# A change to a kernel

A Trainium2 kernel in raw Bass. Each change is traced through the code before it is run; then its result is given, and at the end why.

## The inputs

From the reference program:

~~~python
kernel_name = 'mk_vit_tower_cls_d1_tok_img2048_r4_cd61d4'
~~~

The reference program's inputs, by name, type and shape:

~~~text
x: float32 [16, 256, 64, 2]
cls_tok: float32 [1, 1, 512]
L0_tok_log_dt: float32 [256]
L0_tok_B_ri: float32 [256, 64, 2]
L0_tok_inv_A_real: float32 [256, 64]
L0_tok_A_imag: float32 [256, 64]
L0_attn_gamma: float32 [512]
L0_attn_beta: float32 [512]
L0_attn_W_in: float32 [512, 384]
L0_attn_b_in: float32 [384]
L0_attn_W_out: float32 [128, 512]
L0_attn_b_out: float32 [512]
L0_attn_W_skip: float32 [512, 512]
L0_attn_b_skip: float32 [512]
L0_ffn_gate_w: float32 [512, 8]
L0_ffn_w_gate: float32 [8, 512, 352]
L0_ffn_w_up: float32 [8, 512, 352]
L0_ffn_w_down: float32 [8, 352, 512]
L0_ffn_sw_gate: float32 [512, 704]
L0_ffn_sw_up: float32 [512, 704]
L0_ffn_sw_down: float32 [704, 512]
~~~

## The kernel

This version passes the check below. Parts that the changes do not touch are left out, as marked.

~~~python
import concourse.bass as bass
from concourse import mybir
from contextlib import ExitStack
F32 = mybir.dt.float32
F16 = mybir.dt.float16
I32 = mybir.dt.int32
ALU = mybir.AluOpType
ACT = mybir.ActivationFunctionType
AX = mybir.AxisListType
P = 128
B, T, N, D = 16, 256, 64, 512
S = 128
E, H = 8, 352
HS = 2 * H
EPS = 1e-5
KD = D // P
J = T // 2
NB = 8
NA = D // NB
TC = 16
JC = TC // 2
NCH = T // TC
TOK = B * TC
TILES = 1 + 2 * NCH
SHM = 5
SHT = HS - SHM * P
KH = (H + P - 1) // P
HK = [min(P, H - i * P) for i in range(KH)]
SW, SX, SY = 64.0, 256.0, 4.0
SXW = 1.0 / (SX * SW)
CAP = ((B * T + 1 + P - 1) // P + 1) * P
NSLOT = (2 * (B * T + 1) + E * (P - 1)) // P
ZERO = E * CAP
ZT = NSLOT - 2 * (B * T + 1) // P
DUMP = ZERO + ZT * P
NR = DUMP + 2 * P
# ... lines 37 to 39 left out
XW = 2 * D + 32
UNROLL = 8
PER_POOL, PER_DVE = 1, 49
def at_least(eng, sem, value):
    if isinstance(value, int) and value <= 0:
        return
    eng.wait_ge(sem, value)
def apart(eng, sem):
    eng.sem_inc(sem, 1)
class Region:
    def __init__(self, ap):
        self.ap, self.at = ap, 0
    def take(self, shape, dt):
        n = (1 if dt == F16 else 2)
        for d in shape[1:]:
            n *= d
        v = self.ap[:, self.at:self.at + n]
        self.at += n
        if dt != F16:
            v = v.bitcast(dt)
        names = "abcde"[:len(shape) - 1]
        if len(names) > 1:
            v = v.rearrange("p (" + " ".join(names) + ") -> p " + " ".join(names), **dict(zip(names, shape[1:])))
        return v
class Chain:
    def __init__(self, eng, sem):
        self.eng, self.sem, self.n = eng, sem, 0
# ... lines 67 to 72 left out
    def do(self, ins):
        ins.then_inc(self.sem, 1)
        self.n += 1
    def sync(self):
        self.eng.wait_ge(self.sem, self.value())
    def link(self, ins):
        self.do(ins)
        self.sync()
# ... lines 81 to 87 left out
def vit_tower(nc, x, cls_tok, log_dt, b_ri, inv_a_real, a_imag, gamma, beta, w_in, b_in, w_out, b_out,
              w_skip, b_skip, gate_w, w_gate, w_up, w_down, sw_gate, sw_up, sw_down, out):
    top = ExitStack()
    def sem(name):
        return top.enter_context(nc.semaphore(name))
    def sb_in(stack):
# ... lines 94 to 100 stand in the diff
        psum = [top.enter_context(nc.psum_tensor(f"bank{i}", [P, D], F32)) for i in range(8)]
        tok = keep("tok", [P, TILES], I32)
        run = keep("run", [P, E], F32)
        ident16 = keep("ident16", [P, P], F16)
        pcol = keep("pcol", [P, 1], F32)
        zrow = keep("zrow", [P, XW], F16)
        rev = keep("rev", [P, 2, E], F32)
        tbl = keep("tbl", [P, 5, NSLOT], I32)
        jn = keep("jn", [P, NSLOT], F32)
        jp = keep("jp", [P, NSLOT], F32)
        jf = keep("jf", [P, TILES], F32)
        ecap = keep("ecap", [P, E], F32)
# ... lines 113 to 118 stand in the diff
        sb = keep
        wsgu = high.take([P, KD, 2, 2 * HS], F16)
        wsd = high.take([P, SHM + 1, 2, D], F16)
        win = high.take([P, KD, 2, 3 * S], F16)
        wskip = high.take([P, KD, 2, D], F16)
# ... lines 124 to 147 left out
        with ExitStack() as ph0:
            t0 = sb_in(ph0)
# ... lines 150 to 167 left out
                   for h in range(2)]
            NST = len(st)
            io = t0("io", [P, 2, E], I32)
            pi = t0("pi", [P, 1], I32)
# ... lines 172 to 177 stand in the diff
            p_sc = sem("p_sc")
            st_hi = sem("st_hi")
            st_lo = sem("st_lo")
            p_act = sem("p_act")
            p_gp = sem("p_gp")
# ... lines 183 to 235 left out
            def _(sp):
# ... lines 237 to 247 left out
                sp.wait_ge(p_gp, 17)
                none = xs_d[ZERO:ZERO + ZT * P, :].bitcast(I32).rearrange("(z p) w -> p z w", p=P)
                sp.dma_start(none[:, :, 0:D], zrow[:].bitcast(I32)[:, 0:D].rearrange("p (o w) -> p o w", o=1).broadcast_to([P, ZT, D])).then_inc(p_z, 16)
                sp.dma_start(none[:, :, D:D + 16], zt[:]).then_inc(p_z, 16)
# ... lines 252 to 258 left out
            def _(gp):
                nc.gpsimd.memset(ident16[:], 0.0).then_inc(p_gp, 1)
                nc.gpsimd.memset(identf[:], 0.0).then_inc(p_gp, 1)
                nc.gpsimd.memset(tri[:], 1.0).then_inc(p_gp, 1)
                nc.gpsimd.memset(ones16[:], 1.0).then_inc(p_gp, 1)
                nc.gpsimd.memset(zrow[:], 0.0).then_inc(p_gp, 1)
                nc.gpsimd.memset(ones_row[:], 1.0).then_inc(p_gp, 1)
                gp.wait_ge(p_gp, 6)
                for m in (ident16, identf):
                    nc.gpsimd.affine_select(out=m[:], in_=m[:], compare_op=ALU.not_equal, fill=1.0, base=0,
                                            pattern=[[-1, P]], channel_multiplier=1).then_inc(p_gp, 1)
                nc.gpsimd.affine_select(out=tri[:], in_=tri[:], compare_op=ALU.is_gt, fill=0.0, base=0,
# ... lines 271 to 283 stand in the diff
                nc.scalar.activation(pw_[:, 0, 0:2], dtj[:], ACT.Exp).then_inc(p_act, 1)
                nc.scalar.activation(pw_[:, 1, :], aj[:, 0, :], ACT.Exp).then_inc(p_act, 1)
                nc.scalar.activation(gams[:], gam[:], ACT.Copy, scale=SW).then_inc(p_sc, 1)
# ... lines 287 to 293 left out
                for i, (kind, src, n) in enumerate(jobs):
                    act.wait_ge(st_in[i % NST], 16 * (i // NST + 1))
                    if kind == "win":
                        act.wait_ge(p_sc, 1)
                        for k in range(KD):
                            last = nc.scalar.activation(win[:, k, 0, :], staged(i)[:, k, :], ACT.Copy, scale=gams[:, k:k + 1])
                    else:
                        if kind == "d2":
                            nc.scalar.activation(wsd[0:SHT, SHM:SHM + 1, 0, :], staged(i), ACT.Copy, scale=SW)
                        last = nc.scalar.activation(half(kind, 0), staged(i), ACT.Copy, scale=SW)
                    last.then_inc(st_hi, 1)
# ... lines 305 to 311 left out
            def _(pe):
                pe.wait_ge(p_gp, 8)
                def turn(g):
# ... lines 315 to 317 left out
                    for c in range(4):
                        last = nc.tensor.transpose(psum[1 + g % 6][:, c * J:(c + 1) * J],
                                                   xj[:, c0 + c, :, r], identf[:])
                    last.then_inc(p_xt, 1)
                pe.wait_ge(p_ct, 1)
                for r in range(2):
                    last = nc.tensor.transpose(psum[0][:, r * J:(r + 1) * J], dj[:, r, :], identf[:])
                last.then_inc(p_tp, 1)
                pe.wait_ge(p_f, 1)
                for r in range(2):
                    last = nc.tensor.transpose(psum[7][:, r * J:(r + 1) * J], pw_[:, 12 + 2 * r, :], identf[:])
                last.then_inc(p_tp, 1)
# ... lines 330 to 335 left out
                for m in range(3):
                    for k in range(KD):
                        last = nc.tensor.matmul(psum[0][:, m:m + 1], st[0][:, k, m * S:(m + 1) * S],
                                                bet[:, k:k + 1], start=(k == 0), stop=(k == KD - 1))
                last.then_inc(p_cb, 1)
# ... lines 341 to 343 left out
            def _(v):
                ch = Chain(v, p_v)
                link = ch.link
                TT, TS, STT = nc.vector.tensor_tensor, nc.vector.tensor_scalar, nc.vector.scalar_tensor_tensor
                v.wait_ge(p_gp, 16)
# ... lines 349 to 402 left out
                def low_half(i):
                    kind = jobs[i][0]
                    v.wait_ge(st_hi, i + 1)
                    if kind == "win":
                        for k in range(KD):
                            last = STT(win[:, k, 1, :], staged(i)[:, k, :], gams[:, k:k + 1], win[:, k, 0, :], ALU.mult, ALU.subtract)
                    else:
                        last = STT(half(kind, 1), staged(i), SW, half(kind, 0), ALU.mult, ALU.subtract)
                    last.then_inc(st_lo, 1)
# ... lines 412 to 435 left out
                for i in range(2, 8):
                    low_half(i)
                link(TS(mask0[:], pcol[:], 0.0, None, ALU.is_equal))
# ... lines 439 to 444 stand in the diff
                link(TT(bo[:, 2, :], bo[:, 0, :], bo[:, 1, :], ALU.add))
                link(TS(brow[0:1, :], bo[:, 2, :], SW * SY, None, ALU.mult))
                link(STT(brow[32:33, :], bo[:, 2, :], SW * SY, brow[0:1, :], ALU.mult, ALU.subtract))
# ... lines 448 to 466 left out
        r_o = sb("r_o", [P, 2, D], F32)
# ... lines 468 to 490 left out
        yT = sb("yT", [P, 2, TOK], F16)
        sgs = sb("sgs", [P, 2, TOK], F32)
        gf = sb("gf", [P, 2, TOK], F32)
        tokens = Region(sb("tokens", [P, 4 * JC * NA], F16)[:])
        chosen = Region(tokens.ap)
# ... lines 496 to 502 stand in the diff
        ex = sb("ex", [P, 2, 2, E], F32)
        es = sb("es", [P, 2, 2], F32)
        er = sb("er", [P, 2], F32)
        wv = sb("wv", [P, 2], F32)
        rt = sb("rt", [P, 8, 2, E], F32)
        rm = sb("rm", [P, 8, 2], F32)
        m16 = sb("m16", [P, 2, E], F16)
        oh = sb("oh", [P, 2, 2, E], F32)
# ... lines 511 to 519 left out
        ext = [slots_in.take([P, 16], F32) for b in range(UNROLL)]
        BX = [psum[0], psum[3]]
        BU = [psum[1], psum[2]]
        BD, BS, BY, BG, BB = psum[3], psum[4], psum[5], psum[6], psum[7]
# ... lines 524 to 564 left out
        c_ro = sem("c_ro")
# ... lines 566 to 568 left out
        c_wl = sem("c_wl")
        c_wo = sem("c_wo")
        c_v = sem("c_v")
        c_p = sem("c_p")
# ... lines 573 to 579 stand in the diff
            body(-1)
            for k in range(LOOP0):
                body(k)
            with eng.Fori(LOOP0, LOOP1) as k:
# ... lines 584 to 591 left out
        htok = lambda k: not isinstance(k, int) or 1 <= k <= NCH
        rows_of = lambda k: (0 if isinstance(k, int) and k == 0 else k * 2 - 1)
        GB, UB, DB = psum[1], psum[2], psum[5]
        d_w = sem("d_w")
        d_tb = sem("d_tb")
# ... lines 597 to 602 stand in the diff
        d_gu = sem("d_gu")
        d_sg = sem("d_sg")
        d_gf = sem("d_gf")
        d_gh = sem("d_gh")
# ... lines 607 to 634 left out
        with nc.Block() as block:
            @block.sync
            def _(sp):
# ... lines 638 to 647 left out
                def store_unit(u):
                    dst = one(w16_d, u).rearrange("u p n -> (u p) n")
                    sp.dma_start(dst[:, 0:UG], hgu[:].rearrange("p k h n -> p (k h n)")).then_inc(c_wo, 16)
                    sp.dma_start(dst[:, UG:UW], hdn[:].rearrange("p k h n -> p (k h n)")).then_inc(c_wo, 16)
                def load(i, b):
                    row = sp.value_load(tbl[0:1, 1, bass.ds(i, 1)], min_val=0, max_val=NR - P)
                    sp.dma_start_transpose(xT[b][:].rearrange("p h k t -> p (h k) t"), xs_d[bass.ds(row, P), 0:2 * D]).then_inc(d_xl[b], 16)
                    sp.dma_start(ext[b][:].bitcast(I32), xs_d[bass.ds(row, P), 2 * D:XW].bitcast(I32)).then_inc(d_xl[b], 16)
                def body(k):
# ... lines 657 to 664 left out
                    elif k + 1 == 0:
                        sp.dma_start(hx[:, 0, :], cls_tok.rearrange("a b d -> (a b) d").broadcast_to([P, D])).then_inc(c_hx, 32)
                    if htok(k - 1):
                        sp.wait_ge(c_wl, k - 1)
                        store_unit(k - 2)
                    if htok(k):
# ... lines 671 to 680 stand in the diff
                        sp.wait_ge(d_tb, 1)
                        for b in range(2):
                            load(b, b)
# ... lines 684 to 697 stand in the diff
                def serve(i, b):
                    sp.wait_ge(d_gl, i + 1)
                    apart(sp, d_sps)
                    at_least(sp, d_dn, i - 3)
# ... lines 702 to 708 left out
                    if isinstance(i, int) and i < 2 * E and i % 2:
                        u = E + i // 2
                        sp.dma_start(wexp[:, u, :], w16_d[u]).then_inc(d_w, 16)
                sp.wait_ge(c_dn, (NCH + 1) * 2)
                sp.wait_ge(d_w, 16)
# ... lines 714 to 724 stand in the diff
                gp.wait_ge(c_cst, 1)
                def link(ins):
                    ch.link(ins)
                    apart(gp, c_sep)
                TT, TS = nc.gpsimd.tensor_tensor, nc.gpsimd.tensor_scalar
# ... lines 730 to 732 left out
                def body(k):
                    if has(k + 1):
                        n = k + 1
                        gp.wait_ge(c_st2, n + 1)
                        apart(gp, c_sep)
                        TT(inv2[:], var2[:], power[:], ALU.pow).then_inc(c_pw2, 1)
                    if has(k - 1):
                        n = k - 1
                        at_least(gp, c_sca, n * 64)
                        link(nc.gpsimd.tensor_copy(x3t[:, 0:tiles(n), E], tok[:, bass.ds(rows_of(n), tiles(n))]))
                        gp.wait_ge(c_sl, n + 1)
# ... lines 744 to 750 stand in the diff
                                nc.gpsimd.indirect_dma_start(
                                    out=xs_d.bitcast(I32), out_offset=bass.IndirectOffsetOnAxis(ap=sl[:, i, c:c + 1], axis=0),
                                    in_=x3w[:, i, :].bitcast(I32), in_offset=None,
                                ).then_inc(c_sca, 32 // tiles(n))
                    if has(k):
                        n, nt = k, tiles(k)
                        for i in range(nt):
                            gp.wait_ge(c_st3, n * 2 + (i + 1) * 2 // nt)
                            apart(gp, c_sep)
# ... lines 760 to 766 stand in the diff
                    gp.wait_ge(d_ld, i + 1)
                    at_least(gp, d_wv, i - 1)
                    nc.gpsimd.tensor_tensor(ex[:, b % 2, 0, :], base[:], ld[:, b % 2, :], ALU.pow).then_inc(d_ex, 1)
                def add_rows(i, b):
                    gp.wait_ge(d_ye, i + 1)
                    apart(gp, d_seg)
                    for h in range(2):
                        if isinstance(i, int) and i < 3:
                            at_least(gp, d_ys[h], (i + 1 - h) // 2 * 16)
                        else:
# ... lines 777 to 783 stand in the diff
                    if not isinstance(i, int) or i > 1:
                        add_rows(i - 2, (b - 2) % UNROLL)
                over_tiles(gp, combine)
# ... lines 787 to 789 left out
            def _(pe):
                MM = nc.tensor.matmul
                def split3(dst, stat_of, mov_of, steps):
                    last = None
                    parts = [(0, 0), (0, 1), (1, 0)]
                    for s_, step in enumerate(steps):
                        for a, b in parts:
                            last = MM(dst, stat_of(step, a), mov_of(step, b),
                                      start=(s_ == 0 and a + b == 0), stop=(s_ == len(steps) - 1 and a == 1))
                    return last
                def transposes(bank, rows):
                    for h in range(2):
                        for c in range(KD):
                            last = nc.tensor.transpose(bank[:].bitcast(F16)[:, (h * KD + c) * P:(h * KD + c + 1) * P],
                                                       rows[:, h, c * P:(c + 1) * P], ident16[:])
                    return last
                def features(k):
# ... lines 807 to 810 left out
                    for j in range(JC):
                        for f in range(2):
                            for t in range(2):
                                q = slice(t * N, (t + 1) * N)
                                last = MM(BU[t][:, j * NA:(j + 1) * NA], pp[q, f, j].rearrange("p b c -> p (b c)"),
                                          ea[q, f, j, :], start=(f == 0), stop=(f == 1))
                                if j == JC - 1 and f == 1:
                                    last.then_inc(c_tokm, 1)
                def rows3(n, i):
# ... lines 820 to 826 left out
                    transposes(BX[i], x3r[:, i]).then_inc(c_t3, 2 // tiles(n))
                def body(k):
                    if has(k - 1):
# ... lines 830 to 832 left out
                        for m in range(SHM + 1):
                            at_least(pe, c_gm, n * 6 + m - 1)
                            bank = BU[m % 2]
                            if m < SHM:
                                for g in range(2):
                                    c0 = g * SHM * P + m * P
                                    last = split3(bank[:, g * TOK:g * TOK + w], lambda s_, a: wsgu[:, s_, a, c0:c0 + P],
                                                  lambda s_, b: x3T[:, b, s_, 0:w], range(KD))
                            else:
                                last = split3(bank[:, 0:w], lambda s_, a: wsgu[:, s_, a, 2 * SHM * P:2 * HS],
                                              lambda s_, b: x3T[:, b, s_, 0:w], range(KD))
                            last.then_inc(c_up, 1)
# ... lines 845 to 849 left out
                    def project(i):
# ... lines 851 to 861 left out
                        MM(BY[:], ones_row[:], brow[:], start=False, stop=True).then_inc(c_out, 2 // tiles(n))
                    def shared_down(i):
# ... lines 864 to 872 left out
                        last = MM(BD[:], gT[SHT:P, SHM, 0, t], wsd[SHT:P, SHM, 1, :], start=False, stop=True)
                        last.then_inc(c_dn, 2 // tiles(n))
# ... lines 875 to 880 left out
                    if has(k + 1):
# ... lines 882 to 884 left out
                        at_least(pe, c_e3, n * 2 - 2)
                        at_least(pe, c_th, n)
                        for q in range(tiles(n)):
# ... lines 888 to 893 stand in the diff
                        features(k)
                    if has(k):
                        rows3(k, 0)
                    for m in range(3):
                        if has(k + 1):
# ... lines 899 to 901 left out
                            dst = (BG[:, 0:w], BB[:, 0:w], BG[:, TOK:TOK + w])[m]
                            last = split3(dst, lambda s_, a: win[:, s_, a, m * S:(m + 1) * S],
                                          lambda s_, b: x2T[:, b, s_, 0:w], range(KD))
                            if m == 2:
                                last.then_inc(c_gt, 1)
                        if m == 1 and has(k) and tiles(k) == 2:
                            rows3(k, 1)
                    if has(k):
                        n = k
                        pe.wait_ge(c_e3, (n + 1) * 2)
                        for i in range(tiles(n)):
                            t = slice(i * P, (i + 1) * P)
                            last = split3(BS[:, i * E:(i + 1) * E], lambda s_, a: x3T[:, a, s_, t],
                                          lambda s_, b: gw[:, s_, b, :], range(KD))
                        last.then_inc(c_rt, 1)
                pe.wait_ge(c_cst, 2)
                iterate(pe, body)
                def gate_up(i, b, unit):
                    pe.wait_ge(d_xl[b], xcount(i, b))
                    at_least(pe, d_gf, i)
                    for c in range(KD):
                        for a, w in ((0, 0), (0, 1), (1, 0)):
# ... lines 924 to 926 left out
                            last = MM(UB[:, 0:H], xT[b][:, a, c, :], wexp[:, u, o + H:o + 2 * H], start=s_, stop=e_)
                    last.then_inc(d_gu, 1)
                def down(i, b, unit):
                    pe.wait_ge(d_tr[b % 4], turns(i, b))
                    at_least(pe, d_ye, i)
                    for c in range(KH):
                        for a, w in ((0, 0), (0, 1), (1, 0)):
                            o = UG + (c * 2 + w) * (D // 2)
                            last = MM(DB[:], gT2[b % 4][0:HK[c], a, c, :], wexp[0:HK[c], bass.ds(unit, 2), o:o + D // 2],
                                      start=(c == 0 and a + w == 0), stop=(c == KH - 1 and a == 1))
                    last.then_inc(d_dn, 1)
# ... lines 938 to 949 left out
                pe.wait_ge(c_gm, (NCH + 1) * 6)
                pe.wait_ge(c_oev, (NCH + 1) * 2)
# ... lines 952 to 957 left out
            def _(act):
# ... lines 959 to 979 left out
                def body(k):
# ... lines 981 to 1011 left out
                    if has(k + 1):
                        n, nt = k + 1, tiles(k + 1)
                        at_least(act, c_out, (k + 1) * 2)
                        for i in range(nt):
                            act.wait_ge(c_t2, n * 2 + (i + 1) * 2 // nt)
                            A(x2T[:, :, :, i * P:(i + 1) * P].rearrange("p h k t -> p (h k) t"),
                              (psum[0], BG)[i][:].bitcast(F16).rearrange("p (c t) -> p c t", t=P), ACT.Copy).then_inc(c_e2, 2 // nt)
                    def rows_t(i):
                        nt = tiles(k)
                        act.wait_ge(c_t3, k * 2 + (i + 1) * 2 // nt)
                        A(x3T[:, :, :, i * P:(i + 1) * P].rearrange("p h k t -> p (h k) t"),
                          BX[i][:].bitcast(F16).rearrange("p (c t) -> p c t", t=P), ACT.Copy).then_inc(c_e3, 2 // nt)
# ... lines 1024 to 1040 left out
                    if has(k + 1):
# ... lines 1042 to 1045 left out
                        A(tc[:, 0:w], BG[:, TOK:TOK + w], ACT.Tanh, bias=cb[:, 2:3], scale=SXW).then_inc(c_th, 1)
                    if isinstance(k, int) and k == NCH - 1:
                        act.wait_ge(c_tokm, NCH * 2)
# ... lines 1049 to 1061 left out
            def _(v):
                ch = Chain(v, c_v)
                link = ch.link
                TT, TS, STT = nc.vector.tensor_tensor, nc.vector.tensor_scalar, nc.vector.scalar_tensor_tensor
                RED = nc.vector.tensor_reduce
# ... lines 1067 to 1105 left out
                def glow(n, m):
# ... lines 1107 to 1109 left out
                    TT(low, gf[p0:P, m % 2, 0:w], gT[p0:P, m, 0, 0:w], ALU.subtract).then_inc(c_gl, 1)
                def gprod(n, m):
# ... lines 1112 to 1115 left out
                    STT(gf[p0:P, m % 2, 0:w], u, SXW, sgs[p0:P, m % 2, 0:w], ALU.mult, ALU.mult).then_inc(c_gm, 1)
                def choose(n):
# ... lines 1118 to 1134 left out
                    if nt == 1:
                        link(TS(oh[:, :, 0, :], oh[:, :, 0, :], mask0[:, 0:1], None, ALU.mult))
                    TT(m16[:, 0:nt, :], oh[:, 0, 0:nt, :], oh[:, 1, 0:nt, :], ALU.add).then_inc(c_m, 1)
                def place(n):
# ... lines 1139 to 1144 stand in the diff
                    for c in range(2):
                        link(TT(rt[:, 3, 0:nt, :], oh[:, c, 0:nt, :], rt[:, 2, 0:nt, :], ALU.mult))
                        link(RED(rm[:, 4 + c, 0:nt], rt[:, 3, 0:nt, :], AX.X, ALU.add))
                    both = rm[:, 4:6, 0:nt].rearrange("p c i -> p i c")
                    if nt == 1:
                        link(TT(rm[:, 7, :], rm[:, 4:6, 0], dump_s[:], ALU.add))
# ... lines 1151 to 1156 stand in the diff
                    v.wait_ge(c_th, n + 1)
                    ch.do(TS(om[:, 0:w], th[:, 0:w], -0.5, 0.5, ALU.mult, ALU.add))
                    ch.do(TS(al[:, 0:w], th[:, 0:w], 0.5, 0.5, ALU.mult, ALU.add))
                    link(TS(bb[:, 0:w], BB[:, 0:w], SXW, cb[:, 1:2], ALU.mult, ALU.add))
# ... lines 1161 to 1171 left out
                    STT(hsc[:, 0:w], al[:, 0:w], SY, tc[:, 0:w], ALU.mult, ALU.mult).then_inc(c_yf, 1)
# ... lines 1173 to 1179 left out
                def rows_lo(n, i):
                    nt = tiles(n)
                    v.wait_ge(c_hi3, n * 2 + (i + 1) * 2 // nt)
                    STT(x3r[:, i, 1, :], xf[:, i, :], SX, x3r[:, i, 0, :], ALU.mult, ALU.subtract).then_inc(c_lo3, 2 // nt)
                by_j = lambda ap: ap.rearrange("p (o e) -> p o e", o=1).broadcast_to([P, NSLOT, E])
                by_e = lambda ap: ap.rearrange("p (j o) -> p j o", o=1).broadcast_to([P, NSLOT, E])
                def table(part):
# ... lines 1187 to 1195 left out
                    elif part == 1:
# ... lines 1197 to 1202 left out
                        TS(tbl[:, 4, :], jt[:, 3, :], 16.0, 144.0, ALU.max, ALU.min).then_inc(d_tb, 1)
                    else:
# ... lines 1205 to 1211 left out
                        TS(tbl[:, 2, :], jt[:, 3, :], 16.0, 16.0, ALU.mult, ALU.max).then_inc(d_t2, 1)
                        link(TS(used[:, 2, :], rev[:, 0, :], -1.0, float(E), ALU.mult, ALU.add))
                        link(TT(own[:], by_e(jt[:, 0, :]), by_j(used[:, 2, :]), ALU.is_equal))
                def body(k):
                    def stats2(n):
# ... lines 1217 to 1225 left out
                        for i in range(nt):
                            last = nc.vector.bn_aggr(mv[:, 0, i, :], stat[:, 0, i, :])
                        last.then_inc(c_vr2, 1)
                        v.wait_ge(c_vr2, n + 1)
                        TS(var2[:, 0, :], mv[:, 0, :, 1], 1.0 + EPS, EPS * EPS, ALU.mult, ALU.add)
                        TS(var2[:, 1, :], mv[:, 0, :, 1], EPS, None, ALU.add).then_inc(c_st2, 1)
                    if has(k - 1):
                        gprod(k - 1, 0)
                    if has(k):
                        w = cols(k)
                        v.wait_ge(c_yh, k + 1)
                        TT(yT[:, 1, 0:w], hsc[:, 0:w], yT[:, 0, 0:w], ALU.subtract).then_inc(c_yl, 1)
# ... lines 1238 to 1242 left out
                    for m in range(5):
# ... lines 1244 to 1254 left out
                        if m == 0 and isinstance(k, int) and k == -1:
                            for f in range(6):
                                tok_p(1, f)
                        if m in (2, 3) and htok(k + 2):
                            tokens_p(k, m - 1)
# ... lines 1260 to 1265 stand in the diff
                    if has(k + 1):
                        n, nt = k + 1, tiles(k + 1)
                        v.wait_ge(c_pw2, n + 1)
                        at_least(v, c_hi3, 2 * n - 2)
                        for i in range(nt):
                            last = TS(xf[:, i, :], hx[:, i, :], mv[:, 0, i, 0:1], inv2[:, 0, i:i + 1], ALU.subtract, ALU.mult)
                        last.then_inc(c_xf2, 1)
                        if htok(k + 2):
                            tokens_p(k, 3)
                        v.wait_ge(c_hi2, n + 1)
                        STT(x2r[:, 0:nt, 1, :], xf[:, 0:nt, :], SX, x2r[:, 0:nt, 0, :], ALU.mult, ALU.subtract).then_inc(c_lo2, 1)
                    for i in range(2):
# ... lines 1278 to 1284 stand in the diff
                        if htok(k + 2) and i == 0:
                            tokens_p(k, 4)
                        if has(k) and i < tiles(k):
                            n, nt = k, tiles(k)
                            v.wait_ge(c_out, n * 2 + (i + 1) * 2 // nt)
                            v.wait_ge(c_prom, n + 1)
                            if has(k - 1):
                                v.wait_ge(c_dev, (k - 1) * 2 + (2 if tiles(k - 1) == 1 else i + 1))
                            link(STT(h2[:, i, :], BS[:], ir[:, i:i + 1], hc[:, i, :], ALU.mult, ALU.add))
                            STT(h2[:, i, :], BY[:], 1.0 / (SW * SY), h2[:, i, :], ALU.mult, ALU.add).then_inc(c_oev, 2 // nt)
# ... lines 1295 to 1299 left out
                            TS(var3[:, i:i + 1], mv[:, 1, i, 1:2], EPS, None, ALU.add).then_inc(c_st3, 2 // nt)
# ... lines 1301 to 1313 left out
                    if htok(k):
                        v.wait_ge(c_wh, k)
                        for g in range(2):
                            STT(hgu[:, :, 1, g * H:(g + 1) * H], rgu[:, g], SW, hgu[:, :, 0, g * H:(g + 1) * H], ALU.mult, ALU.subtract)
# ... lines 1318 to 1323 stand in the diff
                        scan(k + 1)
                ch.do(nc.vector.memset(carry[:], 0.0))
                ch.sync()
# ... lines 1327 to 1331 left out
                def weigh(i, b):
                    v.wait_ge(d_xl[b], xcount(i, b))
                    at_least(v, d_ex, i - 1)
                    RED(lmax[:, b % 2:b % 2 + 1], ext[b][:, 0:E], AX.X, ALU.max).then_inc(d_mx, 1)
                    v.wait_ge(d_mx, i + 1)
                    TS(ld[:, b % 2, :], ext[b][:, 0:E], lmax[:, b % 2:b % 2 + 1], None, ALU.subtract).then_inc(d_ld, 1)
                def weight(i, b):
                    v.wait_ge(d_ex, i + 1)
                    TT(ex[:, b % 2, 1:2, :], ex[:, b % 2, 0:1, :], own[:, bass.ds(i, 1), :], ALU.mult).then_inc(d_se, 1)
                    v.wait_ge(d_se, i + 1)
                    RED(es[:, b % 2, :], ex[:, b % 2, :, :], AX.X, ALU.add).then_inc(d_es, 1)
# ... lines 1343 to 1346 left out
                def out_of(i, b):
# ... lines 1348 to 1350 left out
                    TS(yo[b % 2][:], DB[:], wv[:, b % 2:b % 2 + 1], 1.0 / SW, ALU.mult, ALU.mult).then_inc(d_ye, 1)
                def expert(i, b):
                    v.wait_ge(d_sg, i + 1)
                    at_least(v, d_gl, i)
                    STT(gx[:], UB[:, 0:H], SXW, sg[:], ALU.mult, ALU.mult).then_inc(d_gf, 1)
                    v.wait_ge(d_gh, i + 1)
                    TT(gh[b % 2][:, 1, 0:H], gx[:], gh[b % 2][:, 0, 0:H], ALU.subtract).then_inc(d_gl, 1)
# ... lines 1358 to 1386 left out
~~~

## The check

Each version is built for the chip and then run in the instruction-level simulator with its race detector on. The run must end, and the outputs must be finite and agree with the reference within bounds. A version can fail by a data race, a semaphore race, a deadlock, NaN or inf, wrong values, a read of memory that it has not written, or a refusal by the build. The simulator fills memory that was never written with NaN and refuses most reads of bytes that still belong to an earlier tile. The race detector takes semaphore waits and drains, with what follows from them, as order. Queue order serves between TensorE's matmuls and transposes, except in the row-tile case below; on another engine it does not order a compute instruction's write after an earlier compute instruction's read, whatever the distance. It also counts as data races, when nothing orders them, two engines on one PSUM bank and 32-partition quadrant, reads included; two matmuls from different row tiles of one tiling mode into one bank and quadrant; and two Pool instructions in which different Q7 cores both read or both write the same 16 partitions, the cores being counted from each operand's start partition. A wait on an engine's compute instruction covers its earlier compute instructions. Most reads of SBUF or PSUM bytes last written under another tensor's name are refused, padding included.

## Change 1, to the kernel above

~~~diff
--- before.py
+++ after.py
@@ -94,7 +94,8 @@
         return lambda name, shape, dt: stack.enter_context(nc.sbuf_tensor(name, shape, dt))
     hs_d = nc.dram_tensor("h_tok", [NCH, NB, 2, P, NA], F32).ap()
     xs_d = nc.dram_tensor("x_slots", [NR, XW], F16).ap()
-    rs_d = nc.dram_tensor("sums", [(TILES + 1 + ZT) * P, D], F32).ap()
+    out_rows = out.rearrange("b t d -> (b t) d")
+    pads_d = nc.dram_tensor("pads", [E, 4, P, 16], I32).ap()
     w16_d = nc.dram_tensor("w_halves", [2 * E, P, UW], F16).ap()
     with top:
         keep = sb_in(top)
@@ -113,6 +114,10 @@
         one8 = keep("one8", [P, E], F32)
         used = keep("used", [P, 3, E], F32)
         runi = keep("runi", [P, E], I32)
+        roti = keep("roti", [P, E], I32)
+        qrow = keep("qrow", [P, P], F16)
+        pads = keep("pads_s", [P, E, 16], I32)
+        cab = keep("cab", [P, 2, 2], F16)
         wexp = keep("wexp", [P, 2 * E, UW], F16)
         low = Region(wexp[:, 0:E, :].rearrange("p u w -> p (u w)"))
         high = Region(wexp[:, E:2 * E, :].rearrange("p u w -> p (u w)"))
@@ -172,6 +177,9 @@
             io1 = t0("io1", [P, TILES], I32)
             io2 = t0("io2", [P, NSLOT], I32)
             zt = t0("zt", [P, ZT, 16], I32)
+            toki = t0("toki", [P, TILES], I32)
+            qi = t0("qi", [P, P], I32)
+            tokf = t0("tokf", [P, 8 + 4 + TILES], F32)
             p_in = sem("p_in")
             p_x = sem("p_x")
             st_in = [sem(f"st_in{b}") for b in range(NST)]
@@ -271,13 +279,13 @@
                                         pattern=[[1, P]], channel_multiplier=-1).then_inc(p_gp, 1)
                 nc.gpsimd.iota(io[:], pattern=[[0, 2], [1, E]], base=0, channel_multiplier=0).then_inc(p_gp, 1)
                 nc.gpsimd.iota(pi[:], pattern=[[0, 1]], base=0, channel_multiplier=1).then_inc(p_gp, 1)
-                nc.gpsimd.iota(tok[:], pattern=[[P, TILES]], base=0, channel_multiplier=1).then_inc(p_gp, 1)
-                nc.gpsimd.iota(zrow[:, 2 * D + 16:2 * D + 18].bitcast(I32), pattern=[[0, 1]], base=TILES * P, channel_multiplier=1).then_inc(p_gp, 1)
+                nc.gpsimd.iota(toki[:, 1:TILES], pattern=[[TC, NCH], [8 * (T + 1), 2]], base=1, channel_multiplier=0).then_inc(p_gp, 1)
+                nc.gpsimd.iota(qi[:], pattern=[[1, P]], base=0, channel_multiplier=0).then_inc(p_gp, 1)
                 nc.gpsimd.iota(io1[:], pattern=[[P, TILES]], base=0, channel_multiplier=0).then_inc(p_gp, 1)
                 nc.gpsimd.iota(io2[:], pattern=[[1, NSLOT]], base=0, channel_multiplier=0).then_inc(p_gp, 1)
                 nc.gpsimd.memset(zt[:], 0).then_inc(p_gp, 1)
                 gp.wait_ge(p_gp, 16)
-                nc.gpsimd.iota(zt[:, :, E], pattern=[[P, ZT]], base=(TILES + 1) * P, channel_multiplier=1).then_inc(p_gp, 1)
+                nc.gpsimd.iota(zt[:, :, E], pattern=[[P, ZT]], base=0, channel_multiplier=1).then_inc(p_gp, 1)
             @block.scalar
             def _(act):
                 act.wait_ge(p_in, 9 * 16)
@@ -439,6 +447,21 @@
                 link(TS(dump_s[:, 0:1], mask0[:], -1.0, 1.0, ALU.mult, ALU.add))
                 link(TS(dump_s[:, 1:2], pcol[:], float(DUMP + P), dump_s[:, 0:1], ALU.add, ALU.mult))
                 link(TS(dump_s[:, 0:1], pcol[:], float(DUMP), dump_s[:, 0:1], ALU.add, ALU.mult))
+                c16, crow = tokf[:, 8:9], tokf[:, 9:10]
+                ch.do(nc.vector.memset(tok[:, 0:1], 0))
+                ch.do(nc.vector.memset(pads[:], 0))
+                ch.do(nc.vector.tensor_copy(qrow[:], qi[:]))
+                ch.do(nc.vector.tensor_copy(tokf[:, 12:12 + TILES - 1], toki[:, 1:TILES]))
+                link(TS(tokf[:, 0:7], jn[:, 1:8], float(TC), None, ALU.mult))
+                link(TT(tokf[:, 0:7], pcol[:].broadcast_to([P, 7]), tokf[:, 0:7], ALU.is_ge))
+                link(nc.vector.tensor_reduce(c16, tokf[:, 0:7], AX.X, ALU.add))
+                link(STT(crow, c16, -float(TC), pcol[:], ALU.mult, ALU.add))
+                link(TS(crow, crow, 1.0, None, ALU.add))
+                for i in range(2):
+                    ch.do(TS(cab[:, i, 0:1], c16, 8.0 * i, None, ALU.add))
+                    link(nc.vector.tensor_copy(cab[:, i, 1:2], crow))
+                link(STT(crow, c16, float(T + 1 - TC), pcol[:], ALU.mult, ALU.add))
+                link(TS(tok[:, 1:TILES], tokf[:, 12:12 + TILES - 1], crow, None, ALU.add))
                 v.wait_ge(p_cb, 1)
                 link(TT(cb[:], psum[0][:, 0:3], bin_[:], ALU.add))
                 link(TS(cbh[:], cb[:, 0:1], 0.5, None, ALU.mult))
@@ -496,7 +519,12 @@
         hst = tokens.take([P, JC, 2, NA], F32)
         own = chosen.take([P, NSLOT, E], F32)
         jt = chosen.take([P, 6, NSLOT], F32)
-        cmp1 = sb("cmp1", [P, E, TILES], F32)
+        matches = Region(sb("matches", [P, E * P], F16)[:])
+        counts = Region(matches.ap)
+        ohq = matches.take([P, E, P], F16)
+        cmp1 = counts.take([P, E, TILES], F32)
+        pq = sb("pq", [P, 4, 2, E], F32)
+        rb = sb("rb", [P, 2, E], F32)
         base = sb("base", [P, E], F32)
         lmax = sb("lmax", [P, 2], F32)
         ld = sb("ld", [P, 2, E], F32)
@@ -573,7 +601,7 @@
         c_cst = sem("c_cst")
         tiles = lambda k: 1 if isinstance(k, int) and k == 0 else 2
         cols = lambda k: tiles(k) * P
-        LOOP0, LOOP1 = 2, NCH - 2
+        LOOP0, LOOP1 = 3, NCH - 2
         LAST = NCH + 1
         clampc = lambda k: k if not isinstance(k, int) else min(k, NCH)
         def iterate(eng, body, chain=None, per=None):
@@ -597,6 +625,10 @@
         d_t2 = sem("d_t2")
         c_z = sem("c_z")
         c_ri = sem("c_ri")
+        c_qm = sem("c_qm")
+        c_qp = sem("c_qp")
+        c_pd = sem("c_pd")
+        c_pw = sem("c_pw")
         d_xl = [sem(f"d_xl{b}") for b in range(UNROLL)]
         d_ys = [sem("d_ys0"), sem("d_ys1")]
         d_cl = sem("d_cl")
@@ -671,10 +703,14 @@
                         load_unit(k - 1)
                     if isinstance(k, int) and k == NCH:
                         sp.wait_ge(c_ri, 1)
+                        sp.wait_ge(c_pw, 64)
                         for e in range(E):
+                            turn = sp.value_load(roti[0:1, e:e + 1], min_val=0, max_val=P - 1)
                             row = sp.value_load(runi[0:1, e:e + 1], min_val=0, max_val=ZERO - 3 * P)
-                            sp.dma_start(xs_d[bass.ds(row, 3 * P), :].bitcast(I32).rearrange("(i p) w -> p i w", p=P),
-                                         zrow[:].bitcast(I32).rearrange("p (o w) -> p o w", o=1).broadcast_to([P, 3, XW // 2])).then_inc(c_z, 16)
+                            sp.dma_start(xs_d[bass.ds(row, 3 * P), 2 * D:XW].bitcast(I32),
+                                         pads_d[e].rearrange("r q w -> (r q) w")[bass.ds(turn, 3 * P)]).then_inc(c_z, 16)
+                            sp.dma_start(xs_d[bass.ds(row, 3 * P), 0:2 * D].bitcast(I32).rearrange("(i p) w -> p i w", p=P),
+                                         zrow[:, 0:2 * D].bitcast(I32).rearrange("p (o w) -> p o w", o=1).broadcast_to([P, 3, D])).then_inc(c_z, 16)
                     if isinstance(k, int) and k == LAST:
                         sp.wait_ge(c_wo, 32 * NCH)
                         sp.wait_ge(c_sca, 64 * (NCH + 1))
@@ -684,14 +720,21 @@
                     if has(k - 1):
                         n = k - 1
                         sp.wait_ge(c_dev, (n + 1) * 2)
-                        r0 = rows_of(n)
-                        dst = rs_d[bass.ds(r0 * P, tiles(n) * P)].rearrange("(i p) d -> p i d", p=P)
-                        sp.dma_start(dst, r_o[:, 0:tiles(n), :]).then_inc(c_ro, 16)
+                        if isinstance(n, int) and n == 0:
+                            sp.dma_start(out[0:1, 0, :], r_o[0:1, 0, :]).then_inc(c_ro, 32)
+                        else:
+                            for i in range(2):
+                                dst = out[i * 8:(i + 1) * 8, bass.ds((n - 1) * TC + 1, TC), :]
+                                sp.dma_start(dst, r_o[:, i, :]).then_inc(c_ro, 16)
                     if htok(k + 2):
                         n = k + 2
                         sp.wait_ge(c_toke, n * 2)
                         dst = hs_d[bass.ds(n - 1, 1)].rearrange("q b i (c t) a -> (q b i c) (t a)", t=TC)
                         sp.dma_start(dst, hst[:].rearrange("p j t a -> p (j t a)")).then_inc(c_hst, 16)
+                    if isinstance(k, int) and k == 2:
+                        sp.wait_ge(c_pd, 1)
+                        for r in range(4):
+                            sp.dma_start(pads_d[:, r].rearrange("e q w -> q e w"), pads[:]).then_inc(c_pw, 16)
                 iterate(sp, body)
                 for b in range(2, UNROLL):
                     load(b, b)
@@ -714,11 +757,8 @@
                 over_tiles(sp, serve, 2)
                 for b in range(2):
                     sp.wait_ge(d_ys[b], 16 * ((NSLOT + 1 - b) // 2))
-                sp.dma_start(out[:, 0, :], rs_d[0:1, :].broadcast_to([B, D])).then_inc(d_cl, 16)
-                for n in range(NCH):
-                    sp.dma_start(out[:, 1 + n * TC:1 + (n + 1) * TC, :],
-                                 rs_d[(1 + 2 * n) * P:(3 + 2 * n) * P].rearrange("(c t) d -> c t d", t=TC)).then_inc(d_cl, 16)
-                sp.wait_ge(d_cl, 16 * (NCH + 1))
+                sp.dma_start(out[1:B, 0, :], out[0:1, 0, :].broadcast_to([B - 1, D])).then_inc(d_cl, 16)
+                sp.wait_ge(d_cl, 16)
             @block.gpsimd
             def _(gp):
                 ch = Chain(gp, c_p)
@@ -744,7 +784,7 @@
                         gp.wait_ge(c_hi3, n * 2 + 2)
                         gp.wait_ge(c_lo3, n * 2 + 2)
                         if isinstance(k, int) and k == LAST:
-                            gp.wait_ge(c_z, 16 * E)
+                            gp.wait_ge(c_z, 32 * E)
                         apart(gp, c_sep)
                         for i in range(tiles(n)):
                             for c in range(2):
@@ -760,7 +800,7 @@
                             TT(inv3[:, i:i + 1], var3[:, i:i + 1], power[:, 0, 0:1], ALU.pow).then_inc(c_pw3, 2 // nt)
                 iterate(gp, body, ch, PER_POOL)
                 gp.wait_ge(c_sca, 64 * (NCH + 1))
-                gp.wait_ge(c_ro, 16 * (NCH + 1))
+                gp.wait_ge(c_ro, 32 * (NCH + 1))
                 gp.wait_ge(d_t2, 1)
                 apart(gp, d_seg)
                 def powers(i, b):
@@ -777,7 +817,7 @@
                             done = gp.value_load(tbl[0:1, 2 + h, bass.ds(i, 1)], min_val=16, max_val=8 * (NSLOT + 1))
                             gp.wait_ge(d_ys[h], done)
                         apart(gp, d_seg)
-                    nc.gpsimd.indirect_dma_start(out=rs_d, out_offset=bass.IndirectOffsetOnAxis(ap=ext[b][:, E:E + 1].bitcast(I32), axis=0),
+                    nc.gpsimd.indirect_dma_start(out=out_rows, out_offset=bass.IndirectOffsetOnAxis(ap=ext[b][:, E:E + 1].bitcast(I32), axis=0),
                                                  in_=yo[b % 2][:], in_offset=None, compute_op=ALU.add).then_inc(d_ys[b % 2], 16)
                 def combine(i, b):
                     powers(i, b)
@@ -888,6 +928,12 @@
                             transposes((psum[0], BG)[q], x2r[:, q]).then_inc(c_t2, 2 // tiles(n))
                     if has(k - 1) and tiles(k - 1) == 2:
                         shared_down(1)
+                    if isinstance(k, int) and k == 2:
+                        for i in range(2):
+                            pe.wait_ge(c_qm, i + 1)
+                            for e in range(E):
+                                last = MM(BB[:, (i * E + e) * 2:(i * E + e) * 2 + 2], ohq[:, e, :], cab[:, i, :], start=True, stop=True)
+                            last.then_inc(c_qp, 1)
                     if has(k) and tiles(k) == 2:
                         project(1)
                     if htok(k + 2) and not (isinstance(k, int) and k == -1):
@@ -1139,6 +1185,8 @@
                     nt = tiles(n)
                     v.wait_ge(c_rk, n + 1)
                     at_least(v, c_sca, n * 64)
+                    if isinstance(n, int) and n == 1:
+                        link(nc.vector.tensor_copy(rb[:, 0, :], run[:]))
                     for i in range(nt):
                         link(TT(rt[:, 2, i, :], BS[:, 256 + i * E:256 + (i + 1) * E], run[:], ALU.add))
                         link(TT(run[:], BS[:, 288 + i * E:288 + (i + 1) * E], run[:], ALU.add))
@@ -1151,6 +1199,28 @@
                         nc.vector.tensor_copy(sl[:, 0, :], rm[:, 7, :]).then_inc(c_sl, 1)
                     else:
                         nc.vector.tensor_copy(sl[:], both).then_inc(c_sl, 1)
+                def seats():
+                    bank = lambda ap: ap.rearrange("p (e o) -> p e o", o=1).broadcast_to([P, E, P])
+                    link(TT(rb[:, 1, :], run[:], rb[:, 0, :], ALU.subtract))
+                    for i in range(2):
+                        link(TT(pq[:, 0, i, :], rt[:, 2, i, :], rb[:, 0, :], ALU.subtract))
+                        ch.do(TS(pq[:, 1, i, :], pq[:, 0, i, :], pcol[:], P - 1.0 - i * P, ALU.subtract, ALU.add))
+                        link(STT(pq[:, 2, i, :], pq[:, 0, i, :], -1.0, rb[:, 1, :], ALU.mult, ALU.add))
+                    link(TS(pq[:, 2], pq[:, 2], float(P - 1 - TOK), None, ALU.add))
+                    ch.do(TT(pq[:, 2], pq[:, 2], pq[:, 1], ALU.subtract))
+                    link(TT(pq[:, 3], oh[:, 0], oh[:, 1], ALU.add))
+                    link(TT(pq[:, 2], pq[:, 2], pq[:, 3], ALU.mult))
+                    link(TT(pq[:, 1], pq[:, 1], pq[:, 2], ALU.add))
+                    for i in range(2):
+                        at_least(v, c_qp, i)
+                        TT(ohq[:], qrow[:].rearrange("p (o q) -> p o q", o=1).broadcast_to([P, E, P]), bank(pq[:, 1, i, :]),
+                           ALU.is_equal).then_inc(c_qm, 1)
+                    v.wait_ge(c_qp, 2)
+                    sums = BB[:, 0:4 * E].rearrange("p (i e c) -> p i e c", i=2, c=2)
+                    ch.do(nc.vector.tensor_copy(pq[:, 0:2].rearrange("p i c e -> p i e c"), sums))
+                    ch.sync()
+                    link(TT(pq[:, 0], pq[:, 0], pq[:, 1], ALU.add))
+                    STT(pads[:, :, E], pq[:, 0, 0, :], float(T + 1), pq[:, 0, 1, :], ALU.mult, ALU.add).then_inc(c_pd, 1)
                 def scan(n):
                     w = cols(n)
                     nb = w // TC
@@ -1260,6 +1330,11 @@
                     if has(k - 1):
                         glow(k - 1, 5)
                     if isinstance(k, int) and k == NCH:
+                        link(TT(used[:, 0, :], run[:], ecap[:], ALU.add))
+                        link(TT(cmp1[:, :, 0:TILES - 1], used[:, 0, :].rearrange("p (e o) -> p e o", o=1).broadcast_to([P, E, TILES - 1]),
+                                jf[:, 1:TILES].rearrange("p (o j) -> p o j", o=1).broadcast_to([P, E, TILES - 1]), ALU.is_ge))
+                        link(RED(used[:, 1, :], cmp1[:, :, 0:TILES - 1], AX.X, ALU.add))
+                        link(STT(roti[:], used[:, 1, :], -float(P), used[:, 0, :], ALU.mult, ALU.add))
                         nc.vector.tensor_copy(runi[:], run[:]).then_inc(c_ri, 1)
                     if isinstance(k, int) and k == LAST:
                         table(0)
@@ -1278,7 +1353,7 @@
                         if has(k - 1) and i < tiles(k - 1):
                             n, nt = k - 1, tiles(k - 1)
                             v.wait_ge(c_dn, n * 2 + (i + 1) * 2 // nt)
-                            at_least(v, c_ro, n * 16)
+                            at_least(v, c_ro, n * 32)
                             STT(r_o[:, i, :], BD[:], 1.0 / SW, h2[:, i, :], ALU.mult, ALU.add).then_inc(c_dev, 2 // nt)
                         if isinstance(k, int) and k == LAST and i == 0:
                             table(1)
@@ -1318,6 +1393,8 @@
                         STT(hdn[:, 0:2, 1, :], rdn[:, 0:2, :], SW, hdn[:, 0:2, 0, :], ALU.mult, ALU.subtract)
                         STT(hdn[0:HK[2], 2, 1, :], rdn[0:HK[2], 2, :], SW, hdn[0:HK[2], 2, 0, :], ALU.mult,
                             ALU.subtract).then_inc(c_wl, 1)
+                    if isinstance(k, int) and k == 2:
+                        seats()
                     if has(k + 1):
                         link(STT(irt[:], inv2[:, 0, :], SXW, inv2[:, 1, :], ALU.mult, ALU.mult))
                         link(TT(ir[:], irt[:], var2[:, 0, :], ALU.mult))
~~~

### Trace

1. The diff, hunk by hunk.
- `rs_d` goes; `out_rows` and `pads_d` [8,4,128,16] come.
- New kept tensors are `roti`, `qrow`, `pads`, `cab`; new setup tensors are `toki`, `qi`, `tokf`.
- The iotas now fill `toki[:,1:33]` and `qi`, and `zt` ids start at 0.
- DVE setup builds `tok` and `cab`.
- `matches` (1024 f16) is shared by `ohq` and `cmp1`; `pq` and `rb` are new.
- LOOP0 goes from 2 to 3.
- New semaphores are `c_qm`, `c_qp`, `c_pd`, `c_pw`.
- SP writes pads at k=NCH, stores `r_o` into `out` (`c_ro` is 32 per chunk), and writes `pads_d` at k=2.
- The tail copies only the CLS row.
- Pool's `c_z` and `c_ro` waits double, and the scatter goes to `out_rows`.
- PE gains a k=2 block on BB (psum[7]), between `shared_down(1)` and `project(1)`.
- DVE gains an `rb` copy in `place`, the function `seats`, a `roti` computation at k=NCH, a doubled `c_ro` wait, and `seats()` at k=2.

2. Ids. `toki` holds 1+16m+2056i for 16×2 = 32 columns, matching TILES-1 = 32. `tok` adds c16·(257-16)+p. For p=17, i=1, m=0: 2057+241+17 = 2315 = 9·257+2, which is batch 9, row 2. That is right. In `cab`, p=17 gives c=1 or 9 and crow=2, both exact in f16.

3. Does each seat get exactly one token? `tri` is exclusive, so pq[0] is A, the chosen tokens before token t. An unchosen token's key is A-t+127, so it counts down from 127. A chosen token's key becomes M-A-129. With M=64, unchosen keys run 127..-64 and chosen ones are -65 and below. With M=130, unchosen keys run 127..2 and chosen keys start at 1. Seats 0..127 are each filled once. The arithmetic closes.

4. Stores. For n=0 one DMA adds 32 to `c_ro`; for n=1..16 there are two of 16. The totals are 32, 64, ..., 544, and `at_least(v, c_ro, n * 32)` with Pool's 32·17 agree. DVE writes chunk n of `r_o` only after that count. The source is [128,512] and the destination [8,16,512], with equal element counts; the printed lines do not show whether the builder insists on equal shapes.

5. Do `zt` ids touch unwritten rows of `out`? The ids run 0..895 and include 257, 514 and 771, CLS rows written only by the final copy. The accumulate reads unwritten any of them that it reaches. SP then waits for both `d_ys` and overwrites them. The old pad rows of `rs_d` also had no writer: the removed lines are all its uses, and none writes rows from TILES·P up before the scatter. This accumulate therefore already ran in a version that passes.

6. Pads DMA. `turn` ≤ 127 and 127+384 = 511 fits the 512 rows of `pads_d[e]`. SP waits `c_pw` 64 = 4·16. `roti` is written before the `c_ri` instruction on the same engine. The definition of `ecap` is left out.

7. `matches`. DVE writes `ohq` for i=1 only after `c_qp` 1, and `cmp1` is first used at k=NCH, after `c_qp` 2. No overlap remains.

8. The new PE block, read in issue order in body(2):
`if has(k - 1) and tiles(k - 1) == 2: shared_down(1)`
`pe.wait_ge(c_qm, i + 1)`, for i=0 needing `c_qm` ≥ 1
`if has(k) and tiles(k) == 2: project(1)`
The only increment of `c_qm` is the `is_equal` inside `seats()`. Where does DVE reach that call?

9. DVE body(2), in issue order: the m loop, the `has(k + 1)` part, then `for i in range(2)` with `v.wait_ge(c_out, n * 2 + (i + 1) * 2 // nt)`, n=k=2, nt=2. After that loop comes `if htok(k): v.wait_ge(c_wh, k)` with the weight halves, and only then `if isinstance(k, int) and k == 2: seats()`. The i=0 wait is for 4+1 = 5; the i=1 wait is for 4+2 = 6.

10. Who brings `c_out` to 6? `project` ends in `.then_inc(c_out, 2 // tiles(n))`. Chunk 0 adds 2 in body(0), giving 2. Chunk 1 adds 1+1 in body(1), giving 4. In body(2), `project(0)` gives 5 and `project(1)` gives 6. Some lines of `project` are left out, but its guard `has(k) and tiles(k) == 2` and DVE's n=k agree on the chunk. ACT's `at_least(act, c_out, (k + 1) * 2)` also asks for 6 in body(2).

11. Could another instruction open the circle? PE executes its stream in order, so the `c_qm` wait holds `project(1)`. The Trainium skill's PSUM page says matmuls start and complete in program order; only weight loads are pulled ahead. DVE holds at `c_out` ≥ 6, short of `seats()`. PE therefore waits for DVE's `c_qm`, and DVE for PE's sixth `c_out`. ACT waits for 6 as well. No timing avoids this, and the input data play no part.

12. Would BB have been free? The BB contents for chunk 2 are read by the scan at the end of DVE body(1), before `seats()` in body(2), and PE rewrites BB for chunk 3 later. `seats()` reads BB after `c_qp` 2, and the SP pads store follows `c_pd`. These orders are sound but never exercised.

13. Weighing. The id arithmetic, counts and region reuse close. The unseen `ecap` and the unequal DMA shapes stay small doubts, the latter being one for the build. The circular wait in body(2) is certain on every schedule and comes before any output could be compared. The forecast is a hang at k=2.

Verdict before the run: it deadlocks (chance of passing: 4 in 100).

### Result

The version deadlocked.

~~~text
DeadlockException: Deadlock detected!
simulate(): machine quiescent with 40 timeline(s) still parked — deadlock:
  core 0 I-10312: parked on SemWait { wait: SyncWait { sync_type: semaphore, id: 144, ant_name: Some("c_out"), wait_mode: sem_ge_imm, wait_value: Some(6), wait_reg: None }, receive_overhead_ns: 4 }
  core 0 I-11305: parked on SemWait { wait: SyncWait { sync_type: semaphore, id: 144, ant_name: Some("c_out"), wait_mode: sem_ge_imm, wait_value: Some(6), wait_reg: None }, receive_overhead_ns: 11 }
  core 0 I-1993: parked on SemWait { wait: SyncWait { sync_type: semaphore, id: 146, ant_name: Some("c_st3"), wait_mode: sem_ge_imm, wait_value: Some(6), wait_reg: None }, receive_overhead_ns: 8 }
  core 0 I-3688: parked on SemWait { wait: SyncWait { sync_type: semaphore, id: 179, ant_name: Some("c_qm"), wait_mode: sem_ge_imm, wait_value: Some(1), wait_reg: None }, receive_overhead_ns: 29 }
~~~

## Trying a fix

Step 11 found it: PE is parked on `c_qm` 1, DVE and ACT on `c_out` 6, Pool on `c_st3` 6. The repair calls `seats()` before DVE's second `c_out` wait, then holds PE on `c_pd`, so BB's read precedes its reuse.

~~~diff
--- before.py
+++ after.py
@@ -935,4 +935,5 @@
                                 last = MM(BB[:, (i * E + e) * 2:(i * E + e) * 2 + 2], ohq[:, e, :], cab[:, i, :], start=True, stop=True)
                             last.then_inc(c_qp, 1)
+                        pe.wait_ge(c_pd, 1)
                     if has(k) and tiles(k) == 2:
                         project(1)
@@ -1362,4 +1363,6 @@
                         if has(k) and i < tiles(k):
                             n, nt = k, tiles(k)
+                            if isinstance(k, int) and k == 2 and i == 1:
+                                seats()
                             v.wait_ge(c_out, n * 2 + (i + 1) * 2 // nt)
                             v.wait_ge(c_prom, n + 1)
@@ -1394,6 +1397,4 @@
                         STT(hdn[0:HK[2], 2, 1, :], rdn[0:HK[2], 2, :], SW, hdn[0:HK[2], 2, 0, :], ALU.mult,
                             ALU.subtract).then_inc(c_wl, 1)
-                    if isinstance(k, int) and k == 2:
-                        seats()
                     if has(k + 1):
                         link(STT(irt[:], inv2[:, 0, :], SXW, inv2[:, 1, :], ALU.mult, ALU.mult))
~~~

The message shows PE at `c_qm` while DVE stands at the very wait before which `seats()` now runs, and Pool past `c_sl` 2, so chunk 1 is placed. `seats()` needs only `c_qp`, and PE's new `c_pd` wait needs only `seats()`: the circle is open. What remains is what the hang hid: the unseen `ecap` behind `roti`, whose load is bounded at 127, and accumulates into shared rows of `out`. Chance of passing: 66 in 100.

The patched version passed the check.

The run confirms that the two edits together end the hang and pass; it was not on a chip, and neither edit was tested alone. They cure the fault and keep every part of the change. Given up is an overlap: PE stands at `c_pd` until the sums are read and `pads` is written, before `project(1)`, although the printed lines rewrite BB only at m=1.

## Why change 1 failed

The deciding rule, that each engine waits in its own stream's order, comes from the code and the message. The version before the change passes, so in body(2) `project(1)` cannot have stood behind a wait on work that DVE does after the two-trip loop of that same body, and the sixth `c_out` could come. A chip would hang too: the Trainium skill's page on debugging hangs names unsatisfiable semaphore waits as a cause. Not run there.

The trace in hindsight. Steps 8 to 11 decided it: they found the PE wait ahead of `project(1)`, the late `seats()` call, and the count 2, 4, 5, 6; of these the message shows the parked wait on `c_qm` 1 and the awaited 6. The place of `project(0)` in body(2) rested on left-out lines; DVE's park on 6, past its wait for 5, shows that it ran before PE parked. The stop inside `simulate()` shows that the build took the DMA shapes doubted in step 4. The patched version keeps the id arithmetic, `ecap` use, pad writes and accumulates of steps 2 to 6, so its pass settles those doubts for the simulator.

Step 12 goes too far in calling its orders sound. PE rewrites BB for chunk 3 at m=1 of the same body(2), and in the failing version no printed wait holds that until `seats()` has read the sums: `c_pd` is awaited by SP alone. The hang kept the run from reaching it; lines left out there might hold a wait. The patched version orders it by PE's own `c_pd` wait.

To carry over. When a new wait is inserted into one engine's stream, check which older waits stand before the increment that it needs, and whether the new wait sits ahead of an instruction that feeds them, directly or through another engine.
